# Two-layer float32 decoder with self-, autocorrelation and cross-attention and expert layers

A Trainium2 kernel in Tile, and a series of changes to it. Each change is traced through the code, then its result is given.

The kernel runs eight batches of 128 tokens by 512 features through two decoder layers. Matmuls and transposes on TensorE write PSUM tiles from `ps1` (four one-bank slots) and `ps2` (two two-bank slots), and VectorE and ScalarE move the results to SBUF, with elementwise help from GpSimd. Heads and batches are software-pipelined by hand: `Heads16` and `Heads8` objects are built, exponentiated, transposed and multiplied with the values in successive steps, and `Front` objects prepare the next pair of batches piece by piece. SBUF pools open and close per stage on the left and right sides, so later stages reuse the bytes of earlier ones. Semaphores and slot releases are generated from the tile accesses in code order.

## The inputs

The reference program's inputs, by name, type and shape:

~~~text
x: float32 [8, 128, 512]
ctx_4096: float32 [8, 128, 512]
L0_attn_Wq: float32 [512, 512]
L0_attn_bq: float32 [512]
L0_attn_Wk: float32 [512, 512]
L0_attn_bk: float32 [512]
L0_attn_Wv: float32 [512, 512]
L0_attn_bv: float32 [512]
L0_attn_Wo: float32 [512, 512]
L0_attn_bo: float32 [512]
L0_ffn_base_W: float32 [512, 512]
L0_ffn_gate_W: float32 [28, 512]
L0_ffn_lora_A: float32 [28, 8, 512]
L0_ffn_lora_B: float32 [28, 512, 8]
L1_attn_Wqkv: float32 [1536, 512]
L1_attn_q_ln_w: float32 [512]
L1_attn_q_ln_b: float32 [512]
L1_attn_k_ln_w: float32 [512]
L1_attn_k_ln_b: float32 [512]
L1_attn_Wout: float32 [512, 512]
L1_xattn_Wq: float32 [1536, 512]
L1_xattn_Wk: float32 [384, 512]
L1_xattn_Wv: float32 [384, 512]
L1_xattn_Wo: float32 [512, 1536]
L1_ffn_A: float32 [8, 16, 512]
L1_ffn_B: float32 [8, 512, 16]
L1_ffn_Wr: float32 [8, 512]
L1_ffn_br: float32 [8]
~~~

## The kernel

This version passes the check below.

~~~python
import math
from contextlib import ExitStack
import numpy as np
import concourse.bass as bass
import concourse.tile as tile
from concourse import mybir
from concourse.masks import make_identity
from concourse._compat import with_exitstack
F32 = mybir.dt.float32
AF = mybir.ActivationFunctionType
ALU = mybir.AluOpType
AX = mybir.AxisListType
PSUM = bass.MemoryType.PSUM
P = 128
B, S, D = 8, 128, 512
NC = D // P
H, HD = 32, 16
E0, R0 = 28, 8
XH, KV, XD = 16, 4, 96
G = XH // KV
H1, R1 = 8, 16
TOPK = int(2 * math.log(S))
EPS = 1e-5
SCALE = 1.0 / math.sqrt(HD)
BIG = -1e30
C_CAUSAL, C_HEAD = 0, P
N_MASK = P + 2
T_A, T_I, T_W, T_V, T_J = 0, P, 5 * P, 7 * P, 9 * P
N_DFT = 11 * P
def bc(ap, shape):
    return ap.to_broadcast(shape)
@with_exitstack
def decoder(ctx: ExitStack, tc: tile.TileContext, a: dict, out: bass.AP):
    nc = tc.nc
    glob = ctx.enter_context(tc.tile_pool(name="glob", bufs=1))
    xp = ctx.enter_context(tc.tile_pool(name="xp", bufs=10))
    wp = ctx.enter_context(tc.tile_pool(name="wp", bufs=8))
    sm = ctx.enter_context(tc.tile_pool(name="sm", bufs=4))
    ps1 = ctx.enter_context(tc.tile_pool(name="ps1", bufs=4, space=PSUM))
    ps2 = ctx.enter_context(tc.tile_pool(name="ps2", bufs=2, space=PSUM))
    def stage(name, bufs, side=None):
        return tc.tile_pool(name=name, bufs=bufs, side=side, reuse_waits="tile")
    def bank(name):
        return ps1.tile([P, 512], F32, tag="ps1", name=name)
    def banks(name):
        return ps2.tile([P, 2, 512], F32, tag="ps2", name=name)
    def weight(key):
        src = a[key]
        t = wp.tile([P, 2048], F32, tag="w", name=f"w_{key}")
        n = src.shape[1]
        nc.sync.dma_start(t[:, :n], src)
        return t
    def weight4(key):
        return weight(key).rearrange("p (c o) -> p c o", c=NC)
    ident = glob.tile([P, P], F32, tag="ident", name="ident")
    make_identity(nc, ident)
    neghalf = glob.tile([P, 1], F32, tag="neghalf", name="neghalf")
    nc.gpsimd.memset(neghalf, -0.5)
    masks = glob.tile([P, N_MASK], F32, tag="masks", name="masks")
    vecs = glob.tile([P, 2, NC], F32, tag="vecs", name="vecs")
    wf1 = glob.tile([P, NC * (H1 + H1 * R1) + D], F32, tag="wf1", name="wf1")
    one = glob.tile([1, P], F32, tag="one", name="one")
    nc.gpsimd.memset(one, 1.0)
    br = glob.tile([1, H1 + H1 * R1], F32, tag="br", name="br")
    nc.gpsimd.memset(br, 0.0)
    causal = masks[:, C_CAUSAL : C_CAUSAL + P]
    pair = masks[:, C_HEAD : C_HEAD + 2]
    def mm_acc(ps, pairs):
        n = len(pairs)
        for i, (l, r) in enumerate(pairs):
            nc.tensor.matmul(ps, lhsT=l, rhs=r, start=(i == 0), stop=(i == n - 1))
    def normalize(dst, src, name):
        st = sm.tile([P, 6], F32, tag="bnst", name=f"st_{name}")
        nc.vector.bn_stats(st, src)
        mv = sm.tile([P, 2], F32, tag="bnmv", name=f"mv_{name}")
        nc.vector.bn_aggr(mv, st)
        ve = sm.tile([P, 1], F32, tag="ve", name=f"ve_{name}")
        nc.vector.tensor_scalar(ve, mv[:, 1:2], EPS, None, ALU.add)
        rs = sm.tile([P, 1], F32, tag="rs", name=f"rs_{name}")
        nc.gpsimd.tensor_tensor(rs, ve, neghalf, ALU.pow)
        nc.vector.tensor_scalar(dst, src, mv[:, 0:1], rs, ALU.subtract, ALU.mult)
    def add_norm(x_old, ps, name):
        r = xp.tile([P, D], F32, tag="x", name=f"x_{name}")
        nc.vector.tensor_tensor(r, ps, x_old, ALU.add)
        normalize(r, r, name)
        return r
    def transposed(src, n, width, dst, name, engines):
        for i0 in range(0, n, 4):
            k = min(4, n - i0)
            pt = bank(f"pt_{name}_{i0}")
            for i in range(k):
                nc.tensor.transpose(
                    pt[:width, i * P : (i + 1) * P],
                    src[:, (i0 + i) * width : (i0 + i + 1) * width],
                    ident,
                )
            o = dst[:, i0 : i0 + k, :]
            s = pt[:width, : k * P].rearrange("w (k t) -> w k t", k=k)
            if engines[(i0 // 4) % len(engines)] == "v":
                nc.vector.tensor_copy(o, s)
            else:
                nc.scalar.copy(o, s)
    def padded(v):
        return v[:, :, 0:3:2, :]
    class Heads16:
        def __init__(self, pool, units, bias, o_dst, name):
            self.pool, self.units, self.o_dst, self.name = pool, units, o_dst, name
            s = [banks(f"s_{name}_{i}") for i in range(2)]
            for u, (qT, kbd, _) in enumerate(units):
                for r in range(4):
                    rows = slice(32 * r, 32 * r + 32)
                    nc.tensor.matmul(
                        s[r // 2][:, r % 2, u * 256 : (u + 1) * 256],
                        lhsT=qT[rows, :], rhs=kbd[rows], start=True, stop=True,
                    )
            self.e = pool.tile([P, 16, P], F32, tag="e", name=f"e_{name}", bufs=2)
            self.m = sm.tile([P, 16], F32, tag="m", name=f"m_{name}")
            self.su = sm.tile([P, 16], F32, tag="su_a", name=f"su_{name}")
            for i in range(2):
                h = slice(8 * i, 8 * i + 8)
                bias(self.e[:, h, :], s[i], 2 * i)
                nc.vector.tensor_reduce(self.m[:, h], self.e[:, h, :], AX.X, ALU.max, negate=True)
        def exps(self, half):
            for i in range(8 * half, 8 * half + 8):
                nc.scalar.activation(
                    self.e[:, i, :], self.e[:, i, :], AF.Exp,
                    bias=self.m[:, i : i + 1], accum_out=self.su[:, i : i + 1],
                )
            if half:
                rc = sm.tile([P, 16], F32, tag="rc", name=f"rc_{self.name}")
                nc.vector.reciprocal(rc, self.su)
                self.rb = self.pool.tile([P, 2, 8, HD], F32, tag="rb", name=f"rb_{self.name}", bufs=1)
                nc.gpsimd.tensor_copy(
                    self.rb.rearrange("p u (r x) d -> p u r x d", r=4),
                    bc(rc.rearrange("p (r u x) -> p u r x", r=4, u=2).unsqueeze(4), [P, 2, 4, 2, HD]),
                )
        def turn(self):
            self.pT = self.pool.tile([P, 16, P], F32, tag="pT", name=f"pT_{self.name}", bufs=1)
            for i in range(2):
                pt = banks(f"pt_{self.name}_{i}").rearrange("p r (x q) -> p (r x) q", q=P)
                for k in range(8):
                    nc.tensor.transpose(pt[:, k, :], self.e[:, 8 * i + k, :], ident)
                (nc.scalar.copy if i else nc.vector.tensor_copy)(self.pT[:, 8 * i : 8 * i + 8, :], pt)
            pr = bank(f"pr_{self.name}")
            for u in range(2):
                nc.tensor.transpose(pr[:, u * P : (u + 1) * P], self.rb[:, u].rearrange("p h d -> p (h d)"), ident)
            self.rT = self.pool.tile([P, 2, P], F32, tag="rT", name=f"rT_{self.name}", bufs=1)
            nc.scalar.copy(self.rT, pr[:, : 2 * P].rearrange("p (u q) -> p u q", u=2))
        def out(self):
            o = bank(f"o_{self.name}")
            for u, (_, _, v) in enumerate(self.units):
                v = v() if callable(v) else v
                for x in range(2):
                    for r in range(4):
                        nc.tensor.matmul(
                            o[32 * r : 32 * r + 32, u * P : (u + 1) * P],
                            lhsT=v[:, 48 * r + 16 * x : 48 * r + 16 * x + 32],
                            rhs=self.pT[:, 4 * r + 2 * u + x, :], start=(x == 0), stop=(x == 1),
                        )
            nc.vector.tensor_tensor(self.o_dst, o[:, : 2 * P].rearrange("p (u q) -> p u q", u=2), self.rT, ALU.mult)
    xs = [None] * B
    autos = ctx.enter_context(ExitStack())
    cp = autos.enter_context(stage("c0", 1, side="right"))
    attn = ctx.enter_context(ExitStack())
    ap = attn.enter_context(stage("a0", 2))
    bqkv = ap.tile([P, 2, D], F32, tag="bqkv", name="bqkv", bufs=1)
    bq4 = ap.tile([P, NC], F32, tag="bq4", name="bq4", bufs=1)
    dft = cp.tile([P, N_DFT], F32, tag="dft", name="dft")
    idle = ap.tile([P, 16, P], F32, tag="e", name="idle")
    nc.vector.memset(idle[:, 0:4, :], 0.0)
    nobody = bank("nobody")
    for _ in range(2):
        nc.tensor.matmul(nobody, lhsT=idle[:, 0, :], rhs=idle[:, 0:4, :].rearrange("p a q -> p (a q)"), start=True, stop=True)
    cts = [None] * B
    def by_columns(key):
        t = wp.tile([P, NC, NC, P], F32, tag="w", name=f"w_{key}")
        return t, [lambda f=f: nc.sync.dma_start(t[:, f], a[key][:, f]) for f in range(NC)]
    def tokens(p, parts=1):
        t = ap.tile([P, NC, 2 * P], F32, tag="xT", name=f"xT0_{p}")
        for i in range(0, NC, NC // parts):
            nc.sync.dma_start(t[:, i : i + NC // parts], a["xT"][:, p, i : i + NC // parts])
        return t
    def context(p):
        for b in (2 * p, 2 * p + 1):
            cts[b] = cp.tile([P, D], F32, tag="ct", name=f"ct_{b}", bufs=4)
            nc.sync.dma_start(cts[b], a["ctx"][b])
    wq, wq_parts = by_columns("L0_Wq")
    wk, wk_parts = by_columns("L0_Wk")
    wq_parts[0]()
    xts = [tokens(0, 2)]
    nc.sync.dma_start(vecs, a["vecs"])
    wk_parts[0]()
    nc.sync.dma_start(masks, a["masks"])
    wv = weight4("L0_Wv")
    nc.sync.dma_start(bqkv, a["L0_bvo"].partition_broadcast(P))
    for f in range(1, NC):
        wq_parts[f]()
        wk_parts[f]()
    xts.append(tokens(1))
    wo = weight4("L0_Wo")
    for b in range(B):
        xs[b] = xp.tile([P, D], F32, tag="x", name=f"x_in_{b}")
        nc.sync.dma_start(xs[b], a["x"][b])
    nc.sync.dma_start(dft, a["dft"])
    for p in range(2):
        context(p)
    wbase = weight4("F0_base")
    wlora = weight("F0_lora")
    w1q = weight4("L1_Wq")
    w1k = weight4("L1_Wk")
    nc.sync.dma_start(wf1, a["F1"])
    nc.sync.dma_start(br[:, :H1], a["F1_br"].unsqueeze(0))
    vs = {}
    def values(p, j):
        v = ap.tile([P, H // 2, 3, HD], F32, tag="v", name=f"v0_{p}_{j}", bufs=3)
        nc.gpsimd.memset(v[:, :, 1, :], 0.0)
        vs[p, j] = v
        pv = bank(f"pv0_{p}_{j}")
        mm_acc(pv, [(xts[p][:, c, j * P : (j + 1) * P], wv[:, c, :]) for c in range(NC)])
        by_head = lambda t: t.rearrange("p (a x d) -> p a x d", x=2, d=HD)
        nc.vector.tensor_tensor(padded(v), by_head(pv), by_head(bqkv[:, 0, :]), ALU.add)
    def queries_keys(p, f):
        pq = bank(f"pq0_{p}_{f}")
        mm_acc(pq[:, : 2 * P], [(wq[:, f, c, :], xts[p][:, c, :]) for c in range(NC)])
        qT = ap.tile([P, 2 * P], F32, tag="qT", name=f"qT0_{p}_{f}")
        nc.scalar.activation(qT, pq[:, : 2 * P], AF.Identity, bias=bq4[:, f : f + 1], scale=SCALE)
        pk = bank(f"pk0_{p}_{f}")
        mm_acc(pk[:, : 2 * P], [(wk[:, f, c, :], xts[p][:, c, :]) for c in range(NC)])
        kbd = ap.tile([P, 2, 2 * P], F32, tag="kbd", name=f"kbd0_{p}_{f}")
        nc.vector.scalar_tensor_tensor(
            kbd,
            bc(pk[:, : 2 * P].unsqueeze(1), [P, 2, 2 * P]),
            vecs[:, 1, f : f + 1],
            bc(pair.unsqueeze(2), [P, 2, 2 * P]),
            ALU.add,
            ALU.mult,
        )
        return qT, kbd
    def causal_bias(e, s, r0):
        nc.vector.tensor_tensor(
            e, s.rearrange("p r (x k) -> p (r x) k", k=P), bc(causal.unsqueeze(1), [P, 8, P]), ALU.add
        )
    def projection(b, oT):
        po = bank(f"po0_{b}")
        mm_acc(po, [(oT[:, b % 2, c, :], wo[:, c, :]) for c in range(NC)])
        nc.gpsimd.tensor_tensor(xs[b], xs[b], bqkv[:, 1, :], ALU.add)
        xs[b] = add_norm(xs[b], po, f"a0_{b}")
    def swapped(t):
        return t[:, 1:3, :]
    class Correlated:
        def __init__(self, p):
            self.p, self.bs, self.ex, self.ri = p, (2 * p, 2 * p + 1), [None] * 2, [None] * 2
        def spectra(self):
            ps = {}
            for n, src in (("a", xs), ("b", cts)):
                ps[n] = banks(f"p{n}_{self.p}")
                for i in range(2):
                    for h, b in enumerate(self.bs):
                        nc.tensor.matmul(
                            ps[n][64 * h : 64 * h + 64, i, :],
                            lhsT=dft[:, T_A + 64 * i : T_A + 64 * i + 64], rhs=src[b], start=True, stop=True,
                        )
                if n == "a":
                    xa = cp.tile([P, 3, D], F32, tag="sp", name=f"xa_{self.p}", bufs=2)
                    nc.scalar.copy(xa[:, 0:2, :], ps[n])
                    nc.scalar.copy(xa[:, 2, :], ps[n][:, 0, :])
            self.pr = [cp.tile([P, 2, D], F32, tag="prod", name=f"pr_{self.p}_{i}", bufs=3) for i in range(2)]
            nc.vector.tensor_tensor(self.pr[0], ps["b"], xa[:, 0:2, :], ALU.mult)
            nc.vector.tensor_tensor(self.pr[1], ps["b"], swapped(xa), ALU.mult)
        def correlate(self):
            pc = banks(f"pc_{self.p}")
            for i in range(NC):
                cols = slice(i * P, (i + 1) * P)
                for n in range(4):
                    for h in range(2):
                        rows = slice(64 * h, 64 * h + 64)
                        nc.tensor.matmul(
                            pc[:, h, cols], lhsT=self.pr[n // 2][rows, n % 2, cols],
                            rhs=dft[rows, T_I + n * P : T_I + (n + 1) * P], start=(n == 0), stop=(n == 3),
                        )
            self.co = cp.tile([P, 2, NC, P], F32, tag="co", name=f"co_{self.p}")
            nc.scalar.copy(self.co.rearrange("p h c t -> p h (c t)"), pc)
        def chosen(self, h):
            b, co = self.bs[h], self.co[:, h]
            top = sm.tile([P, NC, 8], F32, tag="top", name=f"top_{b}")
            nxt = sm.tile([P, NC, 8], F32, tag="nxt", name=f"nxt_{b}")
            wk1 = cp.tile([P, NC, P], F32, tag="wk1", name=f"wk1_{b}")
            wk2 = cp.tile([P, NC, P], F32, tag="wk2", name=f"wk2_{b}")
            for i in range(NC):
                nc.vector.max(top[:, i, :], co[:, i, :])
                nc.vector.match_replace(wk1[:, i, :], top[:, i, :], co[:, i, :], BIG)
                nc.vector.max(nxt[:, i, :], wk1[:, i, :])
            nc.vector.memset(nxt[:, :, TOPK - 8 :], BIG)
            for i in range(NC):
                nc.vector.match_replace(wk2[:, i, :], nxt[:, i, :], wk1[:, i, :], BIG)
            ex = cp.tile([P, NC, P], F32, tag="ex", name=f"ex_{b}", bufs=2)
            nc.gpsimd.tensor_tensor(ex, co, bc(top[:, :, 0:1], [P, NC, P]), ALU.subtract)
            nc.scalar.activation(ex, ex, AF.Exp)
            nc.vector.scalar_tensor_tensor(ex, wk2, BIG, ex, ALU.is_equal, ALU.mult)
            su = sm.tile([P, NC], F32, tag="su", name=f"su_{b}")
            nc.vector.tensor_reduce(su, ex, AX.X, ALU.add)
            rc = sm.tile([P, NC], F32, tag="rcw", name=f"rcw_{b}")
            nc.vector.reciprocal(rc, su)
            nc.gpsimd.tensor_tensor(ex, ex, bc(rc.unsqueeze(2), [P, NC, P]), ALU.mult)
            self.ex[h] = ex
        def shifted(self, h):
            b = self.bs[h]
            wT = cp.tile([P, NC, P], F32, tag="wT", name=f"wT_{b}")
            transposed(self.ex[h].rearrange("p c t -> p (c t)"), NC, P, wT, f"wT_{b}", "a")
            pv = banks(f"pvf_{b}")
            pw = banks(f"pw_{b}")
            for i in range(2):
                nc.tensor.matmul(
                    pv[:, i, :], lhsT=dft[:, T_V + i * P : T_V + (i + 1) * P], rhs=cts[b], start=True, stop=True
                )
            for i in range(2):
                nc.tensor.matmul(
                    pw[:, i, :], lhsT=dft[:, T_W + i * P : T_W + (i + 1) * P],
                    rhs=wT.rearrange("p c t -> p (c t)"), start=True, stop=True,
                )
            wf = cp.tile([P, 3, D], F32, tag="sp", name=f"wf_{b}", bufs=2)
            nc.scalar.copy(wf[:, 0:2, :], pw)
            nc.scalar.copy(wf[:, 2, :], pw[:, 0, :])
            vw = [cp.tile([P, 2, D], F32, tag="prod", name=f"vw_{b}_{i}", bufs=3) for i in range(2)]
            nc.vector.tensor_tensor(vw[0], pv, wf[:, 0:2, :], ALU.mult)
            nc.gpsimd.tensor_tensor(vw[0][:, 0, :], vw[0][:, 0, :], vw[0][:, 1, :], ALU.add)
            nc.vector.tensor_tensor(vw[1], pv, swapped(wf), ALU.mult)
            nc.gpsimd.tensor_tensor(vw[1][:, 0, :], vw[1][:, 1, :], vw[1][:, 0, :], ALU.subtract)
            self.ri[h] = [t[:, 0, :] for t in vw]
        def done(self, h):
            b = self.bs[h]
            po = bank(f"poc_{b}")
            mm_acc(po, [(dft[:, T_J + i * P : T_J + (i + 1) * P], self.ri[h][i]) for i in range(2)])
            xs[b] = add_norm(xs[b], po, f"c0_{b}")
        def pieces(self):
            return [
                self.spectra, None,
                self.correlate, lambda: self.chosen(0),
                lambda: self.shifted(0), lambda: self.chosen(1),
                lambda: self.done(0), lambda: self.shifted(1),
                lambda: self.done(1),
            ]
    nc.vector.tensor_scalar(bq4, vecs[:, 0, :], SCALE, None, ALU.mult)
    NP = B // 2
    steps = [(p, f) for p in range(NP) for f in range(NC)]
    begun = 2 * NC
    autos_of = [Correlated(p) for p in range(NP)]
    beside = {}
    for p in range(2):
        for i, piece in enumerate(autos_of[p].pieces()):
            if piece:
                beside.setdefault((begun + NC * p + i // 2, i % 2), []).append(piece)
    def auto(n, place):
        for piece in beside.pop((n, place), []):
            piece()
    oTs = []
    turned = prev = None
    qk = queries_keys(0, 0)
    for n, (p, f) in enumerate(steps):
        if f == 0:
            oTs.append(ap.tile([P, 2, NC, P], F32, tag="oT", name=f"oT0_{p}"))
        qT, kbd = qk
        units = []
        for j in range(2):
            toks = slice(j * P, (j + 1) * P)
            units.append((qT[:, toks], kbd[:, :, toks], lambda p=p, f=f, j=j: vs[p, j].rearrange("p a x d -> p (a x d)")[:, f * 192 : (f + 1) * 192]))
        now = Heads16(ap, units, causal_bias, oTs[p][:, :, f, :], f"a0_{p}_{f}")
        now.exps(0)
        if turned:
            turned.out()
        if n + 1 < len(steps):
            qk = queries_keys(*steps[n + 1])
        if prev:
            prev.turn()
        auto(n, 0)
        now.exps(1)
        if f < 2:
            values(p, f)
        if p and 0 < f < 3:
            projection(2 * p - 3 + f, oTs[p - 1])
        if f == 1 and p and p + 1 < NP:
            xts.append(tokens(p + 1))
        auto(n, 1)
        if n == begun + NC:
            context(2)
        turned, prev = prev, now
    assert set(beside) <= {(len(steps), 0)}
    turned.out()
    prev.turn()
    autos_of[1].done(1)
    autos_of[2].spectra()
    context(3)
    prev.out()
    autos_of[2].correlate()
    for j in range(2):
        projection(B - 2 + j, oTs[NP - 1])
    attn.close()
    w1v = weight4("L1_Wv")
    w1o = weight4("L1_Wo")
    xw = {k: weight(f"X_{k}") for k in ("k", "v")}
    layer = ctx.enter_context(ExitStack())
    fp = layer.enter_context(stage("f0", 2))
    kp = layer.enter_context(stage("a1k", 1))
    qp = layer.enter_context(stage("a1q", 2))
    NG = E0 + E0 * R0
    HG = E0 * R0 // 2
    wga = wlora[:, : NC * NG].rearrange("p (c o) -> p c o", c=NC)
    wlb = wlora[:HG, NC * NG : NC * NG + 2 * D].rearrange("p (j o) -> p j o", j=2)
    lgs = [fp.tile([P, E0 + 6], F32, tag=f"lg{i}", name=f"lg_{i}", bufs=1) for i in range(3)]
    twos = [fp.tile([P, 8], F32, tag=f"two{i}", name=f"two_{i}", bufs=1) for i in range(3)]
    for i in range(3):
        nc.gpsimd.memset(lgs[i][:, E0:], BIG)
        nc.gpsimd.memset(twos[i][:, 2:8], BIG)
    fp_tokens = {}
    def turned_for_experts(b):
        fp_tokens[b] = fp.tile([P, NC, P], F32, tag="xT", name=f"xTf0_{b}", bufs=3)
        transposed(xs[b], NC, P, fp_tokens[b], f"xTf0_{b}", "a")
    def routed(b):
        xT = fp_tokens.pop(b)
        pg = bank(f"pg_{b}")
        mm_acc(pg[:, :NG], [(xT[:, c, :], wga[:, c, :]) for c in range(NC)])
        lg, two = lgs[b % 3], twos[b % 3]
        nc.scalar.copy(lg[:, :E0], pg[:, :E0])
        top = sm.tile([P, 8], F32, tag="topg", name=f"topg_{b}")
        nc.vector.max(top, lg)
        nc.vector.tensor_copy(two[:, 0:2], top[:, 0:2])
        lr = fp.tile([P, E0 + 6], F32, tag="lr", name=f"lr_{b}")
        nc.vector.match_replace(lr, two, lg, BIG)
        gx = fp.tile([P, E0], F32, tag="gx", name=f"gx_{b}")
        nc.vector.tensor_scalar(gx, lg[:, :E0], top[:, 0:1], None, ALU.subtract)
        nc.scalar.activation(gx, gx, AF.Exp)
        nc.vector.scalar_tensor_tensor(gx, lr[:, :E0], BIG, gx, ALU.is_equal, ALU.mult)
        su = sm.tile([P, 1], F32, tag="sug", name=f"sug_{b}")
        nc.vector.tensor_reduce(su, gx, AX.X, ALU.add)
        rc = sm.tile([P, 1], F32, tag="rcg", name=f"rcg_{b}")
        nc.vector.reciprocal(rc, su)
        nc.vector.tensor_scalar(gx, gx, rc, 16.0 / R0, ALU.mult, ALU.mult)
        hs = fp.tile([P, E0, R0], F32, tag="hs", name=f"hs_{b}")
        nc.vector.tensor_tensor(
            hs, pg[:, E0:NG].rearrange("p (e r) -> p e r", e=E0), bc(gx.unsqueeze(2), [P, E0, R0]), ALU.mult
        )
        return xT, hs
    def expert_sum(b, xT, hs):
        hT = fp.tile([HG, 2, P], F32, tag="hT", name=f"hT_{b}")
        transposed(hs.rearrange("p e r -> p (e r)"), 2, HG, hT, f"hT_{b}", "a")
        po = bank(f"pof0_{b}")
        mm_acc(
            po,
            [(xT[:, c, :], wbase[:, c, :]) for c in range(NC)] + [(hT[:, j, :], wlb[:, j, :]) for j in range(2)],
        )
        xs[b] = add_norm(xs[b], po, f"f0_{b}")
    alibi = kp.tile([P, H, P], F32, tag="alibi", name="alibi")
    nc.sync.dma_start(alibi, a["alibi"])
    lnv = kp.tile([P, 4, D], F32, tag="lnv", name="lnv")
    nc.sync.dma_start(lnv, a["L1_ln"].partition_broadcast(P))
    nc.gpsimd.tensor_scalar(lnv[:, 0:2, :], lnv[:, 0:2, :], SCALE, None, ALU.mult)
    def turned_tokens(b):
        xT = qp.tile([P, NC, P], F32, tag="xT", name=f"xTa1_{b}")
        transposed(xs[b], NC, P, xT, f"xTa1_{b}", "a")
        return xT
    def normed(i, b, xT):
        n, w = (("q", w1q), ("k", w1k))[i]
        pq = bank(f"p{n}1_{b}")
        mm_acc(pq, [(xT[:, c, :], w[:, c, :]) for c in range(NC)])
        q = qp.tile([P, D], F32, tag=n, name=f"{n}1_{b}")
        nc.vector.tensor_scalar(q, pq, 8.0, -8.0, ALU.min, ALU.max)
        normalize(q, q, f"{n}1_{b}")
        nc.gpsimd.tensor_tensor(q, q, lnv[:, 2 * i, :], ALU.mult)
        nc.gpsimd.tensor_tensor(q, q, lnv[:, 2 * i + 1, :], ALU.add)
        return q
    def values(b, xT):
        pv = bank(f"pv1_{b}")
        mm_acc(pv, [(xT[:, c, :], w1v[:, c, :]) for c in range(NC)])
        v = qp.tile([P, H // 2, 3, HD], F32, tag="v", name=f"v1_{b}")
        nc.gpsimd.memset(v[:, :, 1, :], 0.0)
        nc.vector.tensor_scalar(padded(v), pv.rearrange("p (a x d) -> p a x d", x=2, d=HD), 8.0, -8.0, ALU.min, ALU.max)
        return v.rearrange("p a x d -> p (a x d)")
    def turned_both(b, q, k):
        qT = ap.tile([P, NC, P], F32, tag="qT", name=f"qT1_{b}")
        transposed(q, NC, P, qT, f"qT1_{b}", "a")
        pt = bank(f"pTk1_{b}")
        for c in range(NC):
            nc.tensor.transpose(pt[:, c * P : (c + 1) * P], k[:, c * P : (c + 1) * P], ident)
        kbd = ap.tile([P, 2, D], F32, tag="kbd", name=f"kbd1_{b}")
        nc.vector.tensor_tensor(kbd, bc(pt.unsqueeze(1), [P, 2, D]), bc(pair.unsqueeze(2), [P, 2, D]), ALU.mult)
        return qT, kbd
    def projection(b, oT):
        po = bank(f"po1_{b}")
        mm_acc(po, [(oT[:, c, :], w1o[:, c, :]) for c in range(NC)])
        xs[b] = add_norm(xs[b], po, f"a1_{b}")
    def alibi_bias(f):
        def bias(e, s, r0):
            heads = alibi[:, 8 * f : 8 * f + 16, :].rearrange("p (u r x) k -> p r u (x k)", u=2, r=4)
            nc.vector.tensor_tensor(
                e.rearrange("p (r u x) k -> p r u (x k)", r=2, u=2),
                s.rearrange("p r (u y) -> p r u y", u=2),
                heads[:, r0 : r0 + 2],
                ALU.add,
            )
        return bias
    routes = {}
    def route(b):
        routes[b] = routed(b)
    def expert(b):
        expert_sum(b, *routes[b])
    T, R, E = turned_for_experts, route, expert
    third, fourth = autos_of[2:]
    T(0)
    third.chosen(0)
    R(0)
    T(1)
    R(1)
    third.shifted(0)
    third.chosen(1)
    E(0)
    T(2)
    third.done(0)
    R(2)
    third.shifted(1)
    fourth.spectra()
    E(1)
    T(3)
    third.done(1)
    fourth.correlate()
    R(3)
    fourth.chosen(0)
    E(2)
    T(4)
    R(4)
    fourth.shifted(0)
    fourth.chosen(1)
    E(3)
    T(5)
    xT = turned_tokens(0)
    fourth.done(0)
    R(5)
    E(4)
    fourth.shifted(1)
    raw = [normed(i, 0, xT) for i in range(2)]
    E(5)
    T(6)
    R(6)
    fourth.done(1)
    autos.close()
    ap = layer.enter_context(stage("a1", 2))
    v = values(0, xT)
    xT = turned_tokens(1)
    qk = turned_both(0, *raw)
    E(6)
    T(7)
    R(7)
    NS = XD // 32
    NX = G * NS
    last_stage = ctx.enter_context(ExitStack())
    cross = [last_stage.enter_context(stage("x1a", 1, side="right"))]
    wxk = xw["k"][:, : NC * KV * XD].rearrange("p (c o) -> p c o", c=NC)
    wxv = xw["v"][:, : NC * KV * XD].rearrange("p (c o) -> p c o", c=NC)
    wqs = []
    class Front:
        def __init__(self, pr):
            self.pr = pr
            self.cT = cross[0].tile([P, NC, 2 * P], F32, tag="cT", name=f"cT_{pr}", bufs=1)
            nc.sync.dma_start(self.cT, a["ctxT"][:, pr])
            self.xT = cross[0].tile([P, NC, 2 * P], F32, tag="xT", name=f"xTx1_{pr}", bufs=1)
            self.v = None
            self.pieces = [lambda j=j: self.values(0, j) for j in range(2)]
            self.pieces.insert(0 if pr else 1, self.tokens)
            self.pieces += [lambda j=j: self.values(1, j) for j in range(2)]
            self.pieces += [lambda n=n: self.keys(n) for n in range(NS)]
            self.pieces += [lambda i=i: self.queries(i) for i in range(0, NX, 2)]
        def tokens(self):
            for j in range(2):
                transposed(xs[2 * self.pr + j], NC, P, self.xT[:, :, j * P : (j + 1) * P], f"xTx1_{self.pr}_{j}", "a")
        def values(self, s, j):
            if self.v is None:
                self.v = cross[self.pr % 2].tile([P, 2, 2, KV * XD], F32, tag="v", name=f"vx_{self.pr}", bufs=1)
            toks = slice(j * P, (j + 1) * P)
            src = self.xT if s else self.cT
            pv = bank(f"pvx_{self.pr}_{j}_{s}")
            mm_acc(pv[:, : KV * XD], [(src[:, c, toks], wxv[:, c, :]) for c in range(NC)])
            nc.vector.tensor_copy(self.v[:, j, s, :], pv[:, : KV * XD])
        def begin(self):
            self.kT = cross[1].tile([P, NS, 2, 2 * P], F32, tag="kT", name=f"kTx_{self.pr}")
            self.qT = cross[1].tile([P, NX, 2 * P], F32, tag="qT", name=f"qTx_{self.pr}")
        def keys(self, n):
            if n == 0:
                self.begin()
            pk = bank(f"pkx_{self.pr}_{n}")
            for s, src in enumerate((self.cT, self.xT)):
                mm_acc(
                    pk[:, s * 2 * P : (s + 1) * 2 * P],
                    [(wxk[:, c, n * P : (n + 1) * P], src[:, c, :]) for c in range(NC)],
                )
            nc.vector.tensor_copy(self.kT[:, n], pk.rearrange("p (s t) -> p s t", s=2))
        def queries(self, i):
            pq = bank(f"pqx_{self.pr}_{i}")
            for d in range(2):
                w = wqs[(i + d) // 4]
                cols = slice((i + d) % 4 * P, ((i + d) % 4 + 1) * P)
                mm_acc(pq[:, d * 2 * P : (d + 1) * 2 * P], [(w[:, c, cols], self.xT[:, c, :]) for c in range(NC)])
            nc.scalar.copy(self.qT[:, i : i + 2, :], pq.rearrange("p (d t) -> p d t", d=2))
        def go(self, n):
            for _ in range(min(n, len(self.pieces))):
                self.pieces.pop(0)()
    front = Front(0)
    turned = prev = oT_before = None
    for b in range(B):
        qT, kbd = qk
        v_now = v
        oT = ap.tile([P, NC, P], F32, tag="oT", name=f"oT1_{b}")
        for f in (0, 2):
            units = []
            for i in (f, f + 1):
                feats = slice(i * P, (i + 1) * P)
                units.append((qT[:, i, :], kbd[:, :, feats], v_now[:, i * 192 : (i + 1) * 192]))
            now = Heads16(ap, units, alibi_bias(f), oT[:, f : f + 2, :], f"a1_{b}_{f}")
            now.exps(0)
            if turned:
                turned.out()
            if b + 1 < B:
                if f == 0:
                    raw = [normed(i, b + 1, xT) for i in range(2)]
                else:
                    qk = turned_both(b + 1, *raw)
                    v = values(b + 1, xT)
            if b == 0:
                E(7) if f == 0 else None
            if b == B - 1:
                front.go(1)
            if prev:
                prev.turn()
            now.exps(1)
            if b == B - 1:
                front.go(1)
            if f == 2:
                if b:
                    projection(b - 1, oT_before)
                if b + 2 < B:
                    xT = turned_tokens(b + 2)
            turned, prev = prev, now
        oT_before = oT
    turned.out()
    prev.turn()
    front.go(1)
    prev.out()
    projection(B - 1, oT)
    layer.close()
    for k in ("q0", "q1", "q2"):
        wqs.append(weight4(f"X_{k}"))
    wos = [weight(f"X_o{i}").rearrange("p (c o) -> p c o", c=4) for i in range(3)]
    with stage("x1b", 2, side="right") as ap, stage("f1", 2, side="right") as fp:
        cross.append(ap)
        NL = H1 + H1 * R1
        wra = wf1[:, : NC * NL].rearrange("p (c o) -> p c o", c=NC)
        wb = wf1[:, NC * NL :]
        class Heads8:
            def __init__(self, qT, kT, su, h0, name):
                self.su, self.h0, self.name = su, h0, name
                sc = [banks(f"s_{name}_{i}") for i in range(2)]
                for u in range(2):
                    for n in range(NS):
                        for g in range(KV):
                            rows = slice(32 * g, 32 * g + 32)
                            nc.tensor.matmul(
                                sc[g // 2][:, g % 2, u * 256 : (u + 1) * 256],
                                lhsT=qT[rows, (h0 + u) * NS + n, :], rhs=kT[rows, n], start=(n == 0), stop=(n == NS - 1),
                            )
                self.s = [t.rearrange("p g (u k) -> p (g u) k", u=2) for t in sc]
                self.m = sm.tile([P, 8], F32, tag="mx", name=f"m_{name}")
                for i in range(2):
                    nc.vector.tensor_reduce(self.m[:, 4 * i : 4 * i + 4], self.s[i], AX.X, ALU.max, negate=True)
                nc.vector.tensor_scalar(self.m, self.m, 1.0 / math.sqrt(XD), None, ALU.mult)
                self.e = ap.tile([P, 8, 2 * P], F32, tag="e", name=f"e_{name}")
            def exps(self, half):
                for i in range(4):
                    j = 4 * half + i
                    nc.scalar.activation(
                        self.e[:, j, :], self.s[half][:, i, :], AF.Exp,
                        bias=self.m[:, j : j + 1], scale=1.0 / math.sqrt(XD), accum_out=self.su[:, j : j + 1],
                    )
            def turn(self, pT):
                for g in range(KV):
                    pt = bank(f"pt_{self.name}_{g}")
                    for s in range(2):
                        for u in range(2):
                            i = 2 * s + u
                            nc.tensor.transpose(
                                pt[:, i * P : (i + 1) * P], self.e[:, 2 * g + u, s * P : (s + 1) * P], ident
                            )
                    o = pT[:, :, g, self.h0 : self.h0 + 2, :].rearrange("p s u t -> p s (u t)")
                    i = pt.rearrange("p (s x) -> p s x", s=2)
                    if g % 2 == 0:
                        nc.vector.tensor_copy(o, i)
                    else:
                        nc.scalar.copy(o, i)
        def spread(b, su):
            rc = sm.tile([P, 2, KV, 2], F32, tag="rcx", name=f"rcx_{b}")
            nc.vector.reciprocal(rc.rearrange("p x g u -> p (x g u)"), su.rearrange("p x i -> p (x i)"))
            rb = ap.tile([P, G, KV, 32], F32, tag="rb", name=f"rbx_{b}", bufs=1)
            nc.gpsimd.tensor_copy(
                rb.rearrange("p (x u) g d -> p x u g d", x=2),
                bc(rc.rearrange("p x g u -> p x u g").unsqueeze(4), [P, 2, 2, KV, 32]),
            )
            return rb
        def turned_spread(b, rb):
            pr = bank(f"prx_{b}")
            for h in range(G):
                nc.tensor.transpose(pr[:, h * P : (h + 1) * P], rb[:, h].rearrange("p g d -> p (g d)"), ident)
            rT = ap.tile([P, 512], F32, tag="rT", name=f"rTx_{b}", bufs=1)
            nc.scalar.copy(rT, pr)
            return rT
        def mixed(b, v, pT, rT, oT):
            for n in range(NS):
                po = bank(f"o_x1_{b}_{n}")
                for s in range(2):
                    for g in range(KV):
                        nc.tensor.matmul(
                            po[32 * g : 32 * g + 32, :],
                            lhsT=v[:, s, g * XD + 32 * n : g * XD + 32 * n + 32],
                            rhs=pT[:, s, g].rearrange("p h t -> p (h t)"), start=(s == 0), stop=(s == 1),
                        )
                nc.vector.tensor_tensor(oT[:, n, :], po, rT, ALU.mult)
        def projection(b, oT):
            po = bank(f"pox_{b}")
            mm_acc(
                po,
                [
                    (oT[:, n, h * P : (h + 1) * P], wos[(h * NS + n) // 4][:, (h * NS + n) % 4, :])
                    for n in range(NS)
                    for h in range(G)
                ],
            )
            xs[b] = add_norm(xs[b], po, f"x1_{b}")
        def turned_low(b):
            xT = fp.tile([P, NC, P], F32, tag="xT", name=f"xTf1_{b}")
            transposed(xs[b], NC, P, xT, f"xTf1_{b}", "a")
            return xT
        def scored(b, xT):
            pl = bank(f"pl_{b}")
            mm_acc(pl[:, :NL], [(xT[:, c, :], wra[:, c, :]) for c in range(NC)] + [(one, br)])
            m = sm.tile([P, 1], F32, tag="m1", name=f"m1_{b}")
            nc.vector.tensor_reduce(m, pl[:, :H1], AX.X, ALU.max, negate=True)
            lg = sm.tile([P, H1], F32, tag="lg1", name=f"lg1_{b}")
            su = sm.tile([P, 1], F32, tag="su1", name=f"su1_{b}")
            nc.scalar.activation(lg, pl[:, :H1], AF.Exp, bias=m, accum_out=su)
            rc = sm.tile([P, 1], F32, tag="rc1", name=f"rc1_{b}")
            nc.vector.reciprocal(rc, su)
            ls = fp.tile([P, H1, R1], F32, tag="ls", name=f"ls_{b}")
            nc.vector.scalar_tensor_tensor(
                ls, pl[:, H1:NL].rearrange("p (h r) -> p h r", h=H1), rc, bc(lg.unsqueeze(2), [P, H1, R1]), ALU.mult, ALU.mult
            )
            return ls
        def turned_heads(b, ls):
            pt = bank(f"pt_lT_{b}")
            nc.tensor.transpose(pt[:, :P], ls.rearrange("p h r -> p (h r)"), ident)
            lT = fp.tile([P, P], F32, tag="lT", name=f"lT_{b}")
            nc.scalar.mul(lT, pt[:, :P], H1 * 32.0 / R1)
            return lT
        def last(b, lT):
            po = bank(f"pof1_{b}")
            nc.tensor.matmul(po, lhsT=lT, rhs=wb, start=True, stop=True)
            y = add_norm(xs[b], po, f"f1_{b}")
            nc.sync.dma_start(out[b], y)
        front.go(14)
        nxt = prev = None
        done, tokens_low, scores_low = [], [], []
        def low_rank():
            heads = (scores_low[0][0], turned_heads(*scores_low.pop(0))) if scores_low else None
            if done and not tokens_low:
                b = done.pop(0)
                tokens_low.append((b, turned_low(b)))
            now = tokens_low.pop(0) if tokens_low else None
            ls = scored(*now) if now else None
            if done:
                b = done.pop(0)
                tokens_low.append((b, turned_low(b)))
            if heads:
                last(*heads)
            if now:
                scores_low.append((now[0], ls))
        mix = None
        for b in range(B):
            pr, j = divmod(b, 2)
            if j == 0 and nxt:
                front = nxt
            toks = slice(j * P, (j + 1) * P)
            su = sm.tile([P, 2, 8], F32, tag="sux", name=f"su_x1_{b}")
            for hh in range(2):
                now = Heads8(front.qT[:, :, toks], front.kT[:, :, :, toks], su[:, hh], 2 * hh, f"x1_{b}_{hh}")
                now.exps(0)
                if b >= B - 2:
                    if hh == 0:
                        low_rank()
                        prev.turn(pT)
                        rT = turned_spread(b - 1, rb)
                        now.exps(1)
                        low_rank()
                    else:
                        mix(rT)
                        pT = ap.tile([P, 2, KV, G, P], F32, tag="pT", name=f"pT_x1_{b}", bufs=1)
                        prev.turn(pT)
                        now.exps(1)
                elif hh == 0:
                    if prev:
                        prev.turn(pT)
                        rT = turned_spread(b - 1, rb)
                    now.exps(1)
                    if j == 0:
                        nxt = Front(pr + 1)
                    nxt.go(1)
                    if mix:
                        mix(rT)
                    nxt.go(1 + j)
                else:
                    nxt.go(3)
                    pT = ap.tile([P, 2, KV, G, P], F32, tag="pT", name=f"pT_x1_{b}", bufs=1)
                    prev.turn(pT)
                    now.exps(1)
                    nxt.go(2)
                prev = now
            rb = spread(b, su)
            def mix(rT, b=b, v=front.v[:, j], pT=pT):
                oT = ap.tile([P, NS, 512], F32, tag="oT", name=f"oTx_{b}", bufs=1)
                mixed(b, v, pT, rT, oT)
                projection(b, oT)
                done.append(b)
        low_rank()
        low_rank()
        prev.turn(pT)
        rT = turned_spread(B - 1, rb)
        mix(rT)
        while done or tokens_low or scores_low:
            low_rank()
def _mask_table():
    q, k = np.arange(P)[:, None], np.arange(P)[None, :]
    t = np.zeros((P, N_MASK), np.float32)
    t[:, C_CAUSAL : C_CAUSAL + P] = np.where(k <= q, 0.0, BIG)
    t[:, C_HEAD : C_HEAD + 2] = (np.arange(P)[:, None] // HD) % 2 == np.arange(2)
    return t
def _alibi_table():
    q, k = np.arange(P)[:, None], np.arange(P)[None, :]
    slopes = np.float32(1.0) / np.power(np.float32(2.0), (np.arange(H, dtype=np.float32) + 1) * np.float32(8.0 / H))
    rel = np.where(k <= q, k - q, -1e32).astype(np.float32)
    return slopes[None, :, None] * rel[:, None, :]
def _dft_table():
    t = np.zeros((P, N_DFT), np.float64)
    s = np.arange(P)
    def waves(n, rows, freqs):
        w = 2 * np.pi * ((rows[:, None] * freqs) % n) / n
        return np.cos(w), np.sin(w)
    f = np.arange(64)
    last = (-1.0) ** s
    cos, sin = waves(S, s, f)
    sin[:, 0] = last
    t[:, T_A : T_A + 64], t[:, T_A + 64 : T_A + P] = cos, sin
    cos, sin = waves(S, f, s)
    c = np.where(f == 0, 1.0, 2.0)[:, None] / S
    parts = [c * cos, c * cos, c * sin, -c * sin]
    parts[1][0] = last / S
    for n, part in enumerate(parts):
        t[:, T_I + n * P :][:, :P] = np.concatenate([part, part])
    n = 2 * S - 1
    cos, sin = waves(n, np.arange(n), s)
    t[:, T_W : T_W + P], t[:, T_W + P : T_W + 2 * P] = cos[:S], sin[:S]
    for i, whole in enumerate((cos, sin)):
        t[: S - 1, T_V + i * P :][:, :P] = whole[: S - 1]
        t[S - 1, T_V + i * P :][:P] = whole[S - 1 :].sum(0)
    c = np.where(s == 0, 1.0, 2.0)[:, None] / n
    cos, sin = waves(n, s, s)
    t[:, T_J : T_J + P], t[:, T_J + P : T_J + 2 * P] = c * cos, c * sin
    return t.astype(np.float32)
def _rows(w):
    return np.ascontiguousarray(w.T.reshape(-1, P, w.shape[0]).transpose(1, 0, 2)).reshape(P, -1)
def _layouts(i):
    x, c = i["x"], i["ctx_4096"]
    xT = x.reshape(B // 2, 2 * P, NC, P).transpose(3, 0, 2, 1)
    cT = c.reshape(B // 2, 2 * S, NC, P).transpose(3, 0, 2, 1)
    wqkv = i["L1_attn_Wqkv"]
    cols = lambda v: v.reshape(NC, P).T
    HG = E0 * R0 // 2
    lora_b = np.zeros((P, 2 * D), np.float32)
    lora_b[:HG] = i["L0_ffn_lora_B"].transpose(0, 2, 1).reshape(2, HG, D).transpose(1, 0, 2).reshape(HG, 2 * D)
    a = {
        "x": x,
        "xT": xT,
        "ctx": c,
        "ctxT": cT,
        "masks": _mask_table(),
        "dft": _dft_table(),
        "alibi": _alibi_table(),
        "vecs": np.stack(
            [cols(i[k]) for k in ("L0_attn_bq", "L0_attn_bk")], axis=1
        ),
        "L1_ln": np.stack([i[f"L1_attn_{k}"] for k in ("q_ln_w", "q_ln_b", "k_ln_w", "k_ln_b")]),
        "L0_bvo": np.stack([i["L0_attn_bv"], i["L0_attn_bo"]]),
        "F0_base": _rows(i["L0_ffn_base_W"]),
        "F0_lora": np.concatenate(
            [_rows(np.concatenate([i["L0_ffn_gate_W"], i["L0_ffn_lora_A"].reshape(E0 * R0, D)])), lora_b], axis=1
        ),
        "F1": np.concatenate(
            [
                _rows(np.concatenate([i["L1_ffn_Wr"], i["L1_ffn_A"].reshape(H1 * R1, D)])),
                i["L1_ffn_B"].transpose(0, 2, 1).reshape(H1 * R1, D),
            ],
            axis=1,
        ),
        "F1_br": i["L1_ffn_br"],
        "L1_Wo": _rows(i["L1_attn_Wout"]),
        "X_v": _rows(i["L1_xattn_Wv"]),
    }
    for n in "qkvo":
        a[f"L0_W{n}"] = _rows(i[f"L0_attn_W{n}"])
        if n in "qk":
            a[f"L0_W{n}"] = a[f"L0_W{n}"].reshape(P, NC, NC, P).transpose(0, 2, 1, 3)
    for n, j in zip("qkv", range(3)):
        a[f"L1_W{n}"] = _rows(wqkv[j * D : (j + 1) * D])
    NS = XD // 32
    wq = i["L1_xattn_Wq"].reshape(KV, G, NS, 32, D).transpose(1, 2, 0, 3, 4).reshape(3, 512, D)
    wo = i["L1_xattn_Wo"].reshape(D, KV, G, NS, 32).transpose(0, 2, 3, 1, 4).reshape(D, 3, 512)
    for j in range(3):
        a[f"X_q{j}"] = _rows(wq[j])
        a[f"X_o{j}"] = _rows(wo[:, j])
    a["X_k"] = _rows(i["L1_xattn_Wk"].reshape(KV, NS, 32, D).transpose(1, 0, 2, 3).reshape(KV * XD, D))
    return {k: np.ascontiguousarray(v) for k, v in a.items()}
def kernel(**inputs):
    import concourse.bacc as bacc
    from concourse.bass_utils import run_bass_kernel_spmd
    arrays = _layouts({k: np.asarray(v) for k, v in inputs.items()})
    nc = bacc.Bacc("TRN2", target_bir_lowering=False, num_devices=1)
    aps = {
        k: nc.dram_tensor(f"in_{k}", v.shape, mybir.dt.from_np(v.dtype), kind="ExternalInput").ap()
        for k, v in arrays.items()
    }
    out = nc.dram_tensor("out_0", (B, S, D), F32, kind="ExternalOutput").ap()
    with tile.TileContext(nc) as tc:
        decoder(tc, aps, out)
    r = run_bass_kernel_spmd(nc, [{f"in_{k}": v for k, v in arrays.items()}], core_ids=[0])
    return r.results[0]["out_0"]
~~~

## The check

Each version is built for the chip and then run in the instruction-level simulator with its race detector on. The run must end, and the outputs must be finite and agree with the reference within bounds. A version can fail by a data race (a PSUM bank conflict among them), a semaphore race, a deadlock, NaN or inf, wrong values, a read of memory that it has not written, or a refusal by the build. The simulator fills memory that was never written with NaN and refuses most reads of bytes that still belong to an earlier tile. Tile gives a tile its slot at its first write; tiles of one tag take their slots in the order in which the code first writes them, while other ready work may be reordered; a deadlock over slots is found when the kernel is built.

## Change 1, to the kernel above

~~~diff
--- before.py
+++ after.py
@@ -166,11 +166,6 @@
     bqkv = ap.tile([P, 2, D], F32, tag="bqkv", name="bqkv", bufs=1)
     bq4 = ap.tile([P, NC], F32, tag="bq4", name="bq4", bufs=1)
     dft = cp.tile([P, N_DFT], F32, tag="dft", name="dft")
-    idle = ap.tile([P, 16, P], F32, tag="e", name="idle")
-    nc.vector.memset(idle[:, 0:4, :], 0.0)
-    nobody = bank("nobody")
-    for _ in range(2):
-        nc.tensor.matmul(nobody, lhsT=idle[:, 0, :], rhs=idle[:, 0:4, :].rearrange("p a q -> p (a q)"), start=True, stop=True)
     cts = [None] * B
     def by_columns(key):
         t = wp.tile([P, NC, NC, P], F32, tag="w", name=f"w_{key}")
@@ -220,16 +215,15 @@
         by_head = lambda t: t.rearrange("p (a x d) -> p a x d", x=2, d=HD)
         nc.vector.tensor_tensor(padded(v), by_head(pv), by_head(bqkv[:, 0, :]), ALU.add)
     def queries_keys(p, f):
-        pq = bank(f"pq0_{p}_{f}")
-        mm_acc(pq[:, : 2 * P], [(wq[:, f, c, :], xts[p][:, c, :]) for c in range(NC)])
+        pqk = bank(f"pqk0_{p}_{f}")
+        mm_acc(pqk[:, : 2 * P], [(wq[:, f, c, :], xts[p][:, c, :]) for c in range(NC)])
         qT = ap.tile([P, 2 * P], F32, tag="qT", name=f"qT0_{p}_{f}")
-        nc.scalar.activation(qT, pq[:, : 2 * P], AF.Identity, bias=bq4[:, f : f + 1], scale=SCALE)
-        pk = bank(f"pk0_{p}_{f}")
-        mm_acc(pk[:, : 2 * P], [(wk[:, f, c, :], xts[p][:, c, :]) for c in range(NC)])
+        nc.scalar.activation(qT, pqk[:, : 2 * P], AF.Identity, bias=bq4[:, f : f + 1], scale=SCALE)
+        mm_acc(pqk[:, 2 * P :], [(wk[:, f, c, :], xts[p][:, c, :]) for c in range(NC)])
         kbd = ap.tile([P, 2, 2 * P], F32, tag="kbd", name=f"kbd0_{p}_{f}")
         nc.vector.scalar_tensor_tensor(
             kbd,
-            bc(pk[:, : 2 * P].unsqueeze(1), [P, 2, 2 * P]),
+            bc(pqk[:, 2 * P :].unsqueeze(1), [P, 2, 2 * P]),
             vecs[:, 1, f : f + 1],
             bc(pair.unsqueeze(2), [P, 2, 2 * P]),
             ALU.add,
@@ -563,14 +557,17 @@
             nc.sync.dma_start(self.cT, a["ctxT"][:, pr])
             self.xT = cross[0].tile([P, NC, 2 * P], F32, tag="xT", name=f"xTx1_{pr}", bufs=1)
             self.v = None
-            self.pieces = [lambda j=j: self.values(0, j) for j in range(2)]
-            self.pieces.insert(0 if pr else 1, self.tokens)
+            self.pieces = [self.tokens] if pr else []
+            self.pieces += [lambda j=j: self.values(0, j) for j in range(2)]
+            self.pieces += [] if pr else [lambda: self.tokens_of(1)]
             self.pieces += [lambda j=j: self.values(1, j) for j in range(2)]
             self.pieces += [lambda n=n: self.keys(n) for n in range(NS)]
             self.pieces += [lambda i=i: self.queries(i) for i in range(0, NX, 2)]
+        def tokens_of(self, j):
+            transposed(xs[2 * self.pr + j], NC, P, self.xT[:, :, j * P : (j + 1) * P], f"xTx1_{self.pr}_{j}", "a")
         def tokens(self):
             for j in range(2):
-                transposed(xs[2 * self.pr + j], NC, P, self.xT[:, :, j * P : (j + 1) * P], f"xTx1_{self.pr}_{j}", "a")
+                self.tokens_of(j)
         def values(self, s, j):
             if self.v is None:
                 self.v = cross[self.pr % 2].tile([P, 2, 2, KV * XD], F32, tag="v", name=f"vx_{self.pr}", bufs=1)
@@ -619,10 +616,9 @@
                 turned.out()
             if b + 1 < B:
                 if f == 0:
-                    raw = [normed(i, b + 1, xT) for i in range(2)]
+                    raw = [normed(0, b + 1, xT)]
                 else:
                     qk = turned_both(b + 1, *raw)
-                    v = values(b + 1, xT)
             if b == 0:
                 E(7) if f == 0 else None
             if b == B - 1:
@@ -630,6 +626,11 @@
             if prev:
                 prev.turn()
             now.exps(1)
+            if b + 1 < B:
+                if f == 0:
+                    raw.append(normed(1, b + 1, xT))
+                else:
+                    v = values(b + 1, xT)
             if b == B - 1:
                 front.go(1)
             if f == 2:
@@ -641,7 +642,7 @@
         oT_before = oT
     turned.out()
     prev.turn()
-    front.go(1)
+    front.tokens_of(0)
     prev.out()
     projection(B - 1, oT)
     layer.close()
~~~

The change drops the `idle` matmuls, gives query and key products one bank `pqk`, delays `normed(1, ...)` and `values` past `now.exps(1)`, and splits the first `Front`'s token transposes in two. Two things are to be checked: whether the second `start=True` group in `pqk` leaves the query sums intact for `qT`, and whether each half of `front.xT` is written before any piece reads it.

`pqk` spans 512 fp32 columns, one bank. Four query matmuls finish columns 0 to 255 before the key group is issued. The Trainium skill's page "PSUM — Partial Sum Buffer" states that a group's first matmul clears written-bits over the bank, not data. No later matmul adds to columns 0 to 255, and the read into `qT` is serialized with the key writes, so the query sums stay intact.

Pair 0's pieces begin `values(0, 0)`, `values(0, 1)`, `tokens_of(1)`, `values(1, 0)`. At `b == B - 1`, `f = 0` and `f = 2` each call `front.go(1)` twice, so these four run inside the loop. The third writes only columns 128 to 255 of each chunk of `xT`. The fourth reads columns 0 to 127.

Those columns are written by `front.tokens_of(0)`, which stands after the loop, so the read has no earlier write to wait for. `x1a` took the right-hand space that `autos.close()` released, where `wk1_7` lay. `values(1, 0)` therefore reads bytes of `xTx1_0` that were never written.

Verdict: it reads memory that it has not written, or goes out of bounds.

Result: the version read memory that it had not written, or went out of bounds.

~~~text
RuntimeError: Attempt to read data for sbuf tensor xTx1_0_3119 (id: 510) accessed memory that's potentially conflicting with
  - wk1_7_2781 (line 281, id: 430)
~~~

## Change 2, to the kernel above

~~~diff
--- before.py
+++ after.py
@@ -166,11 +166,6 @@
     bqkv = ap.tile([P, 2, D], F32, tag="bqkv", name="bqkv", bufs=1)
     bq4 = ap.tile([P, NC], F32, tag="bq4", name="bq4", bufs=1)
     dft = cp.tile([P, N_DFT], F32, tag="dft", name="dft")
-    idle = ap.tile([P, 16, P], F32, tag="e", name="idle")
-    nc.vector.memset(idle[:, 0:4, :], 0.0)
-    nobody = bank("nobody")
-    for _ in range(2):
-        nc.tensor.matmul(nobody, lhsT=idle[:, 0, :], rhs=idle[:, 0:4, :].rearrange("p a q -> p (a q)"), start=True, stop=True)
     cts = [None] * B
     def by_columns(key):
         t = wp.tile([P, NC, NC, P], F32, tag="w", name=f"w_{key}")
@@ -220,16 +215,15 @@
         by_head = lambda t: t.rearrange("p (a x d) -> p a x d", x=2, d=HD)
         nc.vector.tensor_tensor(padded(v), by_head(pv), by_head(bqkv[:, 0, :]), ALU.add)
     def queries_keys(p, f):
-        pq = bank(f"pq0_{p}_{f}")
-        mm_acc(pq[:, : 2 * P], [(wq[:, f, c, :], xts[p][:, c, :]) for c in range(NC)])
+        pqk = bank(f"pqk0_{p}_{f}")
+        mm_acc(pqk[:, : 2 * P], [(wq[:, f, c, :], xts[p][:, c, :]) for c in range(NC)])
         qT = ap.tile([P, 2 * P], F32, tag="qT", name=f"qT0_{p}_{f}")
-        nc.scalar.activation(qT, pq[:, : 2 * P], AF.Identity, bias=bq4[:, f : f + 1], scale=SCALE)
-        pk = bank(f"pk0_{p}_{f}")
-        mm_acc(pk[:, : 2 * P], [(wk[:, f, c, :], xts[p][:, c, :]) for c in range(NC)])
+        nc.scalar.activation(qT, pqk[:, : 2 * P], AF.Identity, bias=bq4[:, f : f + 1], scale=SCALE)
+        mm_acc(pqk[:, 2 * P :], [(wk[:, f, c, :], xts[p][:, c, :]) for c in range(NC)])
         kbd = ap.tile([P, 2, 2 * P], F32, tag="kbd", name=f"kbd0_{p}_{f}")
         nc.vector.scalar_tensor_tensor(
             kbd,
-            bc(pk[:, : 2 * P].unsqueeze(1), [P, 2, 2 * P]),
+            bc(pqk[:, 2 * P :].unsqueeze(1), [P, 2, 2 * P]),
             vecs[:, 1, f : f + 1],
             bc(pair.unsqueeze(2), [P, 2, 2 * P]),
             ALU.add,
@@ -619,10 +613,9 @@
                 turned.out()
             if b + 1 < B:
                 if f == 0:
-                    raw = [normed(i, b + 1, xT) for i in range(2)]
+                    raw = [normed(0, b + 1, xT)]
                 else:
                     qk = turned_both(b + 1, *raw)
-                    v = values(b + 1, xT)
             if b == 0:
                 E(7) if f == 0 else None
             if b == B - 1:
@@ -630,6 +623,11 @@
             if prev:
                 prev.turn()
             now.exps(1)
+            if b + 1 < B:
+                if f == 0:
+                    raw.append(normed(1, b + 1, xT))
+                else:
+                    v = values(b + 1, xT)
             if b == B - 1:
                 front.go(1)
             if f == 2:
~~~

The change removes the `idle` warm-up matmuls, puts the query and key products of `queries_keys` into two halves of one bank `pqk`, and issues `normed(1, ...)` and `values` after `now.exps(1)`. Two things are to be checked: whether the key group's `start=True` leaves the query half's data correct for `qT`, and whether the delayed `values(b + 1, xT)` still reads the `xT` of batch `b + 1`.

`pqk` has 512 fp32 columns, one 2 KiB bank. Four query matmuls accumulate in columns 0 to 255, the activation reads them into `qT`, and four key matmuls accumulate in columns 256 to 511. Accesses by different engines to one bank of a tile are serialized in code order. The Trainium skill's page "PSUM — Partial Sum Buffer" states that the first matmul of a group clears the bank's written-bits and leaves its data. The query columns already hold their four terms and receive no fifth. The key columns are overwritten once and gain three terms, so `qT` and `kbd` both read complete sums.

During batch `b`, `xT` is bound to batch `b + 1`: first by `turned_tokens(1)`, then by `turned_tokens(b + 2)` at the end of `f == 2`. `values(b + 1, xT)` stands above that rebinding. Its `v` has two slots and takes the one of batch `b - 1`, whose last reader, `turned.out()`, is issued earlier in the same pass. Both `normed` calls run at `f == 0`, so `raw` has two entries when `turned_both` unpacks it.

Verdict: it passes the check.

Result: the version passed the check.

## Change 3, on top of change 2

~~~diff
--- before.py
+++ after.py
@@ -562,9 +562,11 @@
             self.pieces += [lambda j=j: self.values(1, j) for j in range(2)]
             self.pieces += [lambda n=n: self.keys(n) for n in range(NS)]
             self.pieces += [lambda i=i: self.queries(i) for i in range(0, NX, 2)]
+        def tokens_of(self, j):
+            transposed(xs[2 * self.pr + j], NC, P, self.xT[:, :, j * P : (j + 1) * P], f"xTx1_{self.pr}_{j}", "a")
         def tokens(self):
             for j in range(2):
-                transposed(xs[2 * self.pr + j], NC, P, self.xT[:, :, j * P : (j + 1) * P], f"xTx1_{self.pr}_{j}", "a")
+                self.tokens_of(j)
         def values(self, s, j):
             if self.v is None:
                 self.v = cross[self.pr % 2].tile([P, 2, 2, KV * XD], F32, tag="v", name=f"vx_{self.pr}", bufs=1)
@@ -639,7 +641,7 @@
         oT_before = oT
     turned.out()
     prev.turn()
-    front.go(1)
+    front.tokens_of(0)
     prev.out()
     projection(B - 1, oT)
     layer.close()
~~~

The change factors `tokens_of(j)` out of `tokens` and replaces the `front.go(1)` after the attention loop with `front.tokens_of(0)`. Two things are to be checked: whether the call writes the first half of `front.xT` with the same tokens that `values(1, 0)` takes from it, and whether the piece left in `front.pieces` runs before `Heads8` and `mixed` need its result.

At `b == B - 1` four `front.go(1)` calls run `values(0, 0)`, `tokens`, `values(0, 1)` and `values(1, 0)`. `tokens` fills both 128-column halves of `xT`, so `values(1, 0)` reads a written half. `front.tokens_of(0)` then transposes `xs[0]` into columns 0 to 127 again. `xs[0]` was last rebound by `projection(0, ...)` during batch 1, and is next rebound in the cross-attention `projection`, so both transposes have one source. The second write is ordered after the reads by `values(1, 0)` and leaves equal data for `keys` and `queries`.

Pair 0 has 1 + 4 + 3 + 6 = 14 pieces. Four are gone, so `values(1, 1)`, three `keys` and six `queries` remain. `front.go(14)` runs `min(14, 10)` = 10 of them ahead of the loop that builds `Heads8`. `values(1, 1)` fills `v[:, 1, 1, :]`, which `mixed` reads for batch 1. Its weight `xw["v"]` stays resident: `X_k`, `X_v`, three `X_q` and three `X_o` tiles fit the eight slots of tag `w`.

Verdict: it passes the check.

Result: the version passed the check.

## Change 4, on top of change 2

~~~diff
--- before.py
+++ after.py
@@ -556,9 +556,8 @@
             self.cT = cross[0].tile([P, NC, 2 * P], F32, tag="cT", name=f"cT_{pr}", bufs=1)
             nc.sync.dma_start(self.cT, a["ctxT"][:, pr])
             self.xT = cross[0].tile([P, NC, 2 * P], F32, tag="xT", name=f"xTx1_{pr}", bufs=1)
-            self.v = None
-            self.pieces = [lambda j=j: self.values(0, j) for j in range(2)]
-            self.pieces.insert(0 if pr else 1, self.tokens)
+            self.v = cross[pr % 2].tile([P, 2, 2, KV * XD], F32, tag="v", name=f"vx_{pr}", bufs=1)
+            self.pieces = [lambda: self.values(0, 0), self.tokens, lambda: self.values(0, 1)]
             self.pieces += [lambda j=j: self.values(1, j) for j in range(2)]
             self.pieces += [lambda n=n: self.keys(n) for n in range(NS)]
             self.pieces += [lambda i=i: self.queries(i) for i in range(0, NX, 2)]
@@ -566,8 +565,6 @@
             for j in range(2):
                 transposed(xs[2 * self.pr + j], NC, P, self.xT[:, :, j * P : (j + 1) * P], f"xTx1_{self.pr}_{j}", "a")
         def values(self, s, j):
-            if self.v is None:
-                self.v = cross[self.pr % 2].tile([P, 2, 2, KV * XD], F32, tag="v", name=f"vx_{self.pr}", bufs=1)
             toks = slice(j * P, (j + 1) * P)
             src = self.xT if s else self.cT
             pv = bank(f"pvx_{self.pr}_{j}_{s}")
@@ -748,13 +745,11 @@
                 ls, pl[:, H1:NL].rearrange("p (h r) -> p h r", h=H1), rc, bc(lg.unsqueeze(2), [P, H1, R1]), ALU.mult, ALU.mult
             )
             return ls
-        def turned_heads(b, ls):
+        def last(b, ls):
             pt = bank(f"pt_lT_{b}")
             nc.tensor.transpose(pt[:, :P], ls.rearrange("p h r -> p (h r)"), ident)
             lT = fp.tile([P, P], F32, tag="lT", name=f"lT_{b}")
             nc.scalar.mul(lT, pt[:, :P], H1 * 32.0 / R1)
-            return lT
-        def last(b, lT):
             po = bank(f"pof1_{b}")
             nc.tensor.matmul(po, lhsT=lT, rhs=wb, start=True, stop=True)
             y = add_norm(xs[b], po, f"f1_{b}")
@@ -763,7 +758,6 @@
         nxt = prev = None
         done, tokens_low, scores_low = [], [], []
         def low_rank():
-            heads = (scores_low[0][0], turned_heads(*scores_low.pop(0))) if scores_low else None
             if done and not tokens_low:
                 b = done.pop(0)
                 tokens_low.append((b, turned_low(b)))
@@ -772,8 +766,8 @@
             if done:
                 b = done.pop(0)
                 tokens_low.append((b, turned_low(b)))
-            if heads:
-                last(*heads)
+            if scores_low:
+                last(*scores_low.pop(0))
             if now:
                 scores_low.append((now[0], ls))
         mix = None
@@ -803,12 +797,11 @@
                         prev.turn(pT)
                         rT = turned_spread(b - 1, rb)
                     now.exps(1)
+                    if mix:
+                        mix(rT)
                     if j == 0:
                         nxt = Front(pr + 1)
-                    nxt.go(1)
-                    if mix:
-                        mix(rT)
-                    nxt.go(1 + j)
+                    nxt.go(2 + j)
                 else:
                     nxt.go(3)
                     pT = ap.tile([P, 2, KV, G, P], F32, tag="pT", name=f"pT_x1_{b}", bufs=1)
~~~

The change creates `Front.v` in the constructor, uses one piece order for every pair, folds `turned_heads` into `last`, and runs `mix` before the next `Front` is made. Two things are to be checked: whether the first write of each `v` follows the last `mix` read of the `v` sharing its slot, and whether two `ls` slots suffice with `scored` ahead of `last`.

Pairs 0 and 2 take `v` from `cross[0]`, pairs 1 and 3 from `cross[1]`, one slot each. The constructor only declares the tile; the slot goes to it at its first write, in `values(0, 0)`. `Front(2)` is made at `b = 2`, `hh == 0`. The pending `mix` there is batch 1's, the last reader of pair 0's `v`, and it stands directly above. At `b = 4` batch 3's `mix`, the last reader of pair 1's `v`, stands above `Front(3)` in the same way. Each first write therefore follows the last read. The `go` calls total 2 + 5 + 3 + 5 = 15 per pair, which covers the 14 pieces before `front = nxt`.

`low_rank` pops an entry of `scores_low` whenever one exists and appends at most one, so one `ls` at most waits on entry. `scored` writes a second, and pool `f1` has two slots. `last` then transposes the older one, scales it by 16 into `lT` and multiplies it with `wb`. The next call's `scored` takes the slot so freed.

Verdict: it passes the check.

Result: the version passed the check.

## Change 5, on top of change 2

~~~diff
--- before.py
+++ after.py
@@ -763,7 +763,6 @@
         nxt = prev = None
         done, tokens_low, scores_low = [], [], []
         def low_rank():
-            heads = (scores_low[0][0], turned_heads(*scores_low.pop(0))) if scores_low else None
             if done and not tokens_low:
                 b = done.pop(0)
                 tokens_low.append((b, turned_low(b)))
@@ -772,8 +771,8 @@
             if done:
                 b = done.pop(0)
                 tokens_low.append((b, turned_low(b)))
-            if heads:
-                last(*heads)
+            if scores_low:
+                last(*scores_low.pop(0))
             if now:
                 scores_low.append((now[0], ls))
         mix = None
@@ -803,12 +802,11 @@
                         prev.turn(pT)
                         rT = turned_spread(b - 1, rb)
                     now.exps(1)
+                    if mix:
+                        mix(rT)
                     if j == 0:
                         nxt = Front(pr + 1)
-                    nxt.go(1)
-                    if mix:
-                        mix(rT)
-                    nxt.go(1 + j)
+                    nxt.go(2 + j)
                 else:
                     nxt.go(3)
                     pT = ap.tile([P, 2, KV, G, P], F32, tag="pT", name=f"pT_x1_{b}", bufs=1)
~~~

The change removes the `heads` step from `low_rank`, passes entries of `scores_low` directly to `last`, and runs `mix(rT)` before the next `Front` is created and its pieces issued. Two things are to be checked: whether the first write of each new `Front.v` follows the last `mix` read of its slot, and whether `last` receives a transposed and scaled `lT` as its `lhsT`.

For pairs 1 to 3 the pieces begin `tokens`, `values(0, 0)`, and `v` is declared inside the first `values` call. `Front(2)` is made at `b = 2` below the call of batch 1's `mix`, the last reader of pair 0's `v` in `cross[0]`. `Front(3)` is made at `b = 4` below batch 3's `mix`, the last reader of pair 1's `v` in `cross[1]`. Every first write of `v` follows the last read of its slot.

`scores_low` holds `(now[0], ls)`, where `ls` has 128 tokens on partitions and 8 × 16 head-rank columns. `last(b, lT)` uses that entry directly as `lhsT`. The transpose and the factor `H1 * 32.0 / R1` = 16 are in `turned_heads`, which no line calls. Since 8 × 16 = 128, the operand has as many values per partition as a real `lT`.

The Trainium skill's page "TensorE: Matmul & The Clock Gate" gives a matmul as `lhsT.T @ rhs`. The contraction thus pairs token k with head-rank row k of `wb`, unscaled. `add_norm` adds these sums to `xs[b]` for all eight batches, so `out` is finite but wrong.

Verdict: it gives wrong values.

Result: the version gave wrong values.

~~~text
output 0 (8, 128, 512): relative error 2.368e-01 (under 2e-2 is asked for); farthest at (0, 63, 63): 10.10161304473877 for 8.05396556854248
~~~
